# A change to a kernel

A Trainium2 kernel in raw Bass. Each change is traced through the code before it is run; then its result is given, and at the end why.

## The kernel

This version passes the check below. Parts that the changes do not touch are left out, as marked.

~~~python
import concourse.bass as bass
from concourse import mybir
from contextlib import ExitStack
N = 6250
D = 256
NE = 106250
P = 128
NT = -(-N // P)
NP = NT * P
LAST = N - (NT - 1) * P
U = 7
VR = 4
# ... lines 13 to 15 left out
KC = D // P
ROW1 = D + 4
Q = 4
# ... lines 19 to 24 stand in the diff
NGR = NC // Q
AHEAD = 4
BEHIND = 5
# ... lines 28 to 30 left out
HIGH = NP // LOW
NPW = NP + W
# ... lines 33 to 36 left out
assert FIRST + LAP * NI + 4 + U <= NBT
# ... lines 38 to 41 left out
E1, F1 = 8, 1024
FC0, FC1 = F0 // P, F1 // P
CAP = -(-(5 * N) // (4 * E1))
RB = -(-CAP // P)
LASTR = CAP - (RB - 1) * P
HALF = (CAP + 1) // 2
DUMP = E1 * CAP
CLEAR = -(-DUMP // (16 * P))
GT = U * P
EM = E1 + 1
# ... lines 52 to 58 left out
UNITS = -(-NLT // 2)
# ... lines 60 to 62 left out
NGK = 124
GROUPS_OF = (NGR, NGR, NGK, NGK)
BEGIN = (0, NGR, 2 * NGR, 2 * NGR + NGK)
PACE = ((242, 7), (242, 7), (410, 3))
# ... lines 67 to 69 left out
READY = [ready_groups(pace, groups) for pace, groups in zip(PACE, GROUPS_OF)]
TAIL = min(t for t in range(NT) if READY[0][t] + AHEAD >= NGR)
EARLY = [{READY[layer][t] + AHEAD: t for t in range(TAIL)} for layer in range(3)]
assert all(g + 4 < NGR for g in EARLY[0] if EARLY[0][g] < TAIL - 1)
assert all(g + DOWN < NGR and g + UP + 1 < NGR for g in EARLY[1] if EARLY[1][g] < TAIL - 1)
assert NT - TAIL == 3 and all(len(early) == TAIL for early in EARLY)
assert all(READY[layer][TAIL - 1] + AHEAD + 2 == GROUPS_OF[layer] for layer in range(3))
# ... lines 77 to 82 left out
assert KEPT[204] == NGR + 2 and RS_ * Q * KV == 160
# ... lines 84 to 90 left out
assert MADE[NGK - 3 + 4] == UNITS + 1
EPS_LN = 1e-5
EPS_DEG = 1e-12
class Count:
    def __init__(self, sem, base=0):
        self.sem, self.base, self.k, self.i, self.per = sem, base, 0, None, 0
# ... lines 97 to 106 left out
    def check(self):
        assert self.k == self.per, (self.k, self.per)
# ... lines 109 to 111 left out
def gnn_ffn(nc, x, src, dst, edge_weight, W6, b6, W7, b7, Wp, bp, Wr, br, W1a, b1a, W2a, b2a, gamma, beta,
# ... lines 113 to 119 left out
    tab1 = nc.dram_tensor("tab1", [NP, ROW1], f32).ap()
    tab2 = nc.dram_tensor("tab2", [NP, D], f32).ap()
    tab3 = nc.dram_tensor("tab3", [NP, D], f32).ap()
    tab4 = nc.dram_tensor("tab4", [NP, D], f32).ap()
    slots_x = nc.dram_tensor("slots_x", [DUMP + NP, ROW1], f32).ap()
    before_y = nc.dram_tensor("before_y", [NP, D], f32).ap()
    meta_d = nc.dram_tensor("meta_d", [2, EC], f32).ap()
    degrees_d = nc.dram_tensor("degrees_d", [3, NP], f32).ap()
# ... lines 128 to 130 left out
    with ctx:
        def sb(name, shape, dt=f32):
            return ctx.enter_context(nc.sbuf_tensor(name, shape, dt))
        def sem(name):
            return ctx.enter_context(nc.semaphore(name))
        X = sb("X", [P, NT * D])
        ACC = sb("ACC", [P, (NT + 1) * D])
        WORK = sb("WORK", [P, 14912])
# ... lines 139 to 141 left out
        EW, NRM, BC = HSB[:, 0:EC], HSB[:, EC:2 * EC], HSB[:, 2 * EC:2 * EC + D]
        assert 2 * EC + D == 8 * D and KS == 18
# ... lines 144 to 171 left out
        IDB = sb("IDB", [P, 2 * RB], i32)
# ... lines 173 to 183 left out
        ZERO = sb("ZERO", [P, 1])
# ... lines 185 to 195 left out
        FILL = sb("FILL", [P, ROW1])
        GBS = sb("GBS", [P, E1])
        GSUM = sb("GSUM", [P, EM])
        B1S = sb("B1S", [P, 2 * FC0])
        B1L = sb("B1L", [P, E1 * FC1])
# ... lines 201 to 207 left out
        def carve(n):
            at[0] += n
            return ACC[:, at[0] - n:at[0]]
# ... lines 211 to 216 left out
        assert at[0] <= (NT + 1) * D
        SETS, SET = NGR // RS_, RS_ * Q * W
        EWO, SDG, SDG_END = ACC[:, 0:3 * NC], ACC[:, 2560:2560 + 3 * SET], 2560 + 3 * SET
        assert 3 * NC <= 2560 <= 2 * EC + EC
        ROWS = [WORK[:, j * ROW1:(j + 1) * ROW1] for j in range(RS_ * Q)]
# ... lines 222 to 227 stand in the diff
        assert RS_ * Q * ROW1 + NPW <= 14912
        WB, WC = WBC[:, 0:KC * D], WBC[:, KC * D:2 * KC * D]
        WG = WBC[:, 0:KC * DG]
# ... lines 231 to 238 left out
        assert NS > AHEAD
# ... lines 240 to 258 left out
        BOUND = WORK[0:1, RS_ * Q * ROW1 + NPW:RS_ * Q * ROW1 + NPW + NGR]
        LATE = WORK[0:1, RS_ * Q * ROW1 + NPW + NGR:RS_ * Q * ROW1 + NPW + NGR + 2]
        assert RS_ * Q * ROW1 + NPW + NGR + 2 <= 14912
# ... lines 262 to 267 left out
        assert 1680 + 5 * BM <= 3520
# ... lines 269 to 275 left out
        assert 580 + 2 * UNITS <= 2 * KC * D and KC * DG <= 580 and 4 * UNITS <= EC and 3 * NG <= 673 and 2 * (NLT + 2 * NL) <= 4 * D
# ... lines 277 to 282 left out
        assert KB + 4032 <= 13376 and KB + 3480 + NK <= 13376 and KB + 2640 + NC <= KB + 3480 and 13964 + NC <= 14912
        assert KB >= RS_ * Q * ROW1 + 4 * D
        META_K = WORK[:, 13056:13056 + 2 * EC]
        GMIN_K, GMAX_K = WBC[:, 0:NG], WBC[:, NG:2 * NG]
        EXF_K = ACC[0:1, (NT - 1) * D + NG:(NT - 1) * D + 2 * NG + 1]
        SPT_K = ACC[0:1, (NT - 1) * D:(NT - 1) * D + NG].bitcast(i32)
        assert 2 * NG + 1 <= 2 * D and NGK <= NG
        REL_K, INT_K = EW[:, 0:EC], NRM[:, 0:EC].bitcast(i32)
        ENDS_K = PRD[:, 0:2 * NB]
        XG = [WORK[:, RS_ * Q * ROW1 + k * D:RS_ * Q * ROW1 + (k + 1) * D] for k in range(2)]
# ... lines 293 to 300 left out
        PA = WORK[:, RK * Q * D:RS_ * Q * ROW1]
# ... lines 302 to 310 left out
        assert D2 >= 11520 + D and D2 + 6 * D <= 13312 and D3 + 3 * D <= 13888 and 3 * D <= 4 * D
        assert 3200 + 4 * D == 11 * PD == RS_ * Q * ROW1 - RK * Q * D and 13888 + 2 * PD <= 14912
        assert 3 * Q * P <= 6 * D and 2 * Q * P <= 4 * D and KS == 18 and len(PIECES) == PARTED
# ... lines 314 to 320 left out
        B2P = ACC[:, 0:2 * D]
        H1 = WORK[:, 0:FC1 * CAP]
        XT1 = WORK[:, 7824:7824 + KC * CAP]
        YS = WORK[:, 9780:9780 + 2 * RB * D]
        W1L = ACC[:, 0:2 * KC * F1]
        W2L = ACC[:, 4096:4096 + 2 * FC1 * D]
        RBF = ACC[:, 8192:8192 + 2 * RB * ROW1]
# ... lines 328 to 330 left out
        WGT = MV[:, 0:2 * RB]
        NX = NT * E1
# ... lines 333 to 336 left out
        NY = E1 * (NT + len(GROUPS))
# ... lines 338 to 344 left out
        assert GZ <= 13120 and GZ + NX + 2 * NY + 2 * D <= 14912
        RING = [WORK[:, u * ROW1:(u + 1) * ROW1] for u in range(RL)]
        RINGS = WORK[:, 0:RL * ROW1].rearrange("p (u d) -> p u d", d=ROW1)
        assert RL * ROW1 <= 8960
# ... lines 349 to 355 left out
        s_kc, s_ks = sem("kept_edges_chosen"), sem("kept_edges_moved")
        s_hsl, s_parts = sem("first_rows_loaded"), sem("first_rows_in_parts")
        s_uo, s_ub, s_uc = sem("unit_onehots_ready"), sem("unit_counts_ready"), sem("unit_counts_copied")
# ... lines 359 to 368 stand in the diff
        s_xin, s_xtp, s_xt = sem("tile_in"), sem("tile_transposed"), sem("transposed_tile_copied")
        s_mm, s_od, s_stg = sem("product_ready"), sem("product_taken"), sem("tile_stored")
        s_st = [sem(f"stores_of_batch_{k}") for k in range(2)]
        s_put = sem("tile_staged")
        s_free, s_tick = sem("groups_summed"), sem("ticks")
        s_row = [sem(f"rows_gathered_{q}") for q in range(RS_)]
        s_rx = [sem(f"first_rows_or_token_rows_gathered_{q}") for q in range(PX)]
        s_sel, s_mx = sem("selection_ready"), sem("selection_more")
        s_p, s_pe = sem("sums_ready"), sem("sums_more")
# ... lines 378 to 400 left out
        s_ei, s_eo = sem("gate_exp_input"), sem("gate_exp_done")
        s_oh, s_cum, s_ix = sem("choices_ready"), sem("positions_summed"), sem("slots_known")
        s_sct = [sem(f"batches_scattered_{k}") for k in range(RL // U)]
        s_lw = [sem(f"expert_loaded_{k}") for k in range(2)]
        s_1t, s_1x, s_1u = sem("rows_transposed"), sem("rows_copied"), sem("up1_product")
        s_1h, s_1d, s_1y = sem("hidden1_ready"), sem("down1_product"), sem("y_taken")
        s_ys = [sem(f"blocks_scattered_{k}") for k in range(2)]
        s_xg, ALL_RX = s_rx[0:U], 16 * Q * 2
        s_idb, s_sum, s_out, s_by = sem("tokens_known"), sem("block_final"), sem("out_stored"), sem("rows_stored")
        s_dv = sem("vector_steps")
        dve = Count(s_dv)
        block = ctx.enter_context(nc.Block())
        TAB1, TAB2, TAB3, TAB4 = range(4)
        NU = 2 * FC0 * 2
# ... lines 415 to 440 stand in the diff
            else:
                engine.wait_ge(s_row[slot_of(layer, g)], 16 * Q * (turn_of(layer, g) // RS_ + 1))
        def per_tile(v, width):
            return v.rearrange("p (t a) -> p t a", a=1).to_broadcast([P, NT, width])
        def by_expert(v):
            return v.rearrange("p (t e) -> p t e", e=E1)
        def by_block(v):
            return v.rearrange("p (c n) -> p c n", c=KC)
        def window_count(engine, g):
            return nc.values_load_multi_w_load_instructions(
                EXTRA[0:1, bass.ds(g, 1)], engines=(engine,), min_val=0, max_val=NP // W,
# ... lines 452 to 455 left out
        def sums(t):
            return ACC[:, t * D:(t + 1) * D]
# ... lines 458 to 467 left out
        def stores_before(k, b):
            return 16 * sum(((NT + 1 - b) // 2 if j in (TAB2, TAB4) else U * (4, 3)[b]) for j in range(k))
# ... lines 470 to 479 left out
        def counts_of(v, j):
            first, end = GROUPS[j]
            return v[:, E1 * (U * first + j):E1 * (U * end + j + 1)]
        def slots_of(v, j):
            return counts_of(v, j).rearrange("p (e s) -> p s e", e=E1)
# ... lines 485 to 490 left out
        def load_edges(engine, into, edges):
            nb, blk = NE // (P * P), P * P
            rr, tail = (NE - nb * blk) // P, NE % P
            engine.dma_start(into[:, 0:nb * P].rearrange("p (k j) -> p k j", j=P),
                             edges[0:nb * blk].rearrange("(k p j) -> p k j", p=P, j=P)).then_inc(s_e, 16)
            engine.dma_start(into[0:rr, nb * P:nb * P + P],
                             edges[nb * blk:nb * blk + rr * P].rearrange("(p j) -> p j", j=P)).then_inc(s_e, 16)
            engine.dma_start(into[rr:rr + 1, nb * P:nb * P + tail],
# ... lines 499 to 508 left out
        assert NGK * 4 // 3 >= 3 * (NT + KC + 3)
# ... lines 510 to 512 left out
        def _(sp):
# ... lines 514 to 519 left out
            def load_chunk_ends(into):
                sp.dma_start(into.rearrange("p (r c) -> p r c", r=2),
                             meta_d.rearrange("(a r) c -> a r c", a=1).to_broadcast([P, 2, EC])).then_inc(s_metal, 16)
# ... lines 523 to 551 left out
            def store_tiles(k, tab):
                for t in range(NT):
                    if 2 <= t <= TAIL:
                        tile_landed(k, t - 2)
                    if t == TAIL:
# ... lines 557 to 563 stand in the diff
                sp.sem_inc(s_stg, NT - TAIL)
            redone = sp.alloc_register("redone_rows")
            sp.reg_mov(redone, 1)
# ... lines 567 to 578 left out
            for sb_t, dr in ((BA, b6), (BC, bp), (GAM, gamma), (BET, beta)):
                sp.dma_start(sb_t[:, :], dr.rearrange("(a d) -> a d", a=1).to_broadcast([P, D])).then_inc(s_par, 16)
            sp.dma_start(GBS[:, :], gate_b.rearrange("(a d) -> a d", a=1).to_broadcast([P, E1])).then_inc(s_par, 16)
            sp.dma_start(WRS[:, :].rearrange("p (k e) -> p k e", k=KC),
                         Wr.rearrange("(k p) e -> p k e", p=P)).then_inc(s_par, 16)
            sp.dma_start(GWS[:, :].rearrange("p (k e) -> p k e", k=KC)[:, :, 0:E1],
# ... lines 585 to 590 left out
            sp.dma_start(tab1_v[:, :, D:ROW1], DOX[:, :].rearrange("p (h c) -> p h c", c=4)).then_inc(s_dost, 16)
            sp.dma_start(ends_d, DST[:, 0:NC]).then_inc(s_metad, 16)
            sp.wait_ge(s_const, 14)
            for k in range(CLEAR):
                sp.dma_start(slots_x[k * 16 * P:(k + 1) * 16 * P, :].rearrange("(t p) d -> p t d", p=P),
                             FILL[:, :].rearrange("p (a d) -> p a d", a=1).to_broadcast([P, 16, ROW1])).then_inc(s_zf, 16)
            with nc.allow_non_contiguous_dma(reason="8192 elements, once"):
                for e in range(E1):
# ... lines 599 to 613 stand in the diff
            store_redone(tab2)
            sp.wait_ge(s_sums, 1)
            for sb_t, dr in ((WB, W7), (WC, Wp)):
# ... lines 617 to 637 left out
            for k, e in enumerate(chosen):
                sp.dma_start(W2S[:, k * FC0 * D:(k + 1) * FC0 * D].rearrange("p (k f) -> p k f", k=FC0),
                             W2a[bass.ds(e, 1), :, :].rearrange("e (k p) f -> p (e k) f", p=P)).then_inc(s_fl, 16)
                sp.dma_start(B2P[:, k * D:(k + 1) * D], b2a[bass.ds(e, 1), :].to_broadcast([P, D])).then_inc(s_fl, 16)
# ... lines 642 to 650 left out
            for sb_t, dr in ((BA, g1), (BB, g2)):
                sp.dma_start(sb_t[:, :], dr.rearrange("(a d) -> a d", a=1).to_broadcast([P, D])).then_inc(s_w, 16)
# ... lines 653 to 661 left out
            for t in range(NT):
                if t:
                    sp.wait_ge(s_own, 16 * t)
                if t >= BK:
                    sp.wait_ge(s_free, 4 + BEGIN[3] + t - BK + RS_ + 2)
                sp.dma_start(FT[t % BK], tab4[t * P:(t + 1) * P, :]).then_inc(s_own, 16)
            def load_expert(e):
# ... lines 669 to 673 left out
                sp.dma_start(B2L[k][:, :], b2[e:e + 1, :].to_broadcast([P, D])).then_inc(s_lw[k], 16)
# ... lines 675 to 686 left out
            for e in range(E1):
                k = e % 2
                if e >= 2:
                    sp.wait_ge(s_1y, RB * (e - 1))
                if e:
                    load_expert(e)
                for r0, r1, rows in PARTS:
                    sp.dma_start(RBF[0:rows, (k * RB + r0) * ROW1:(k * RB + r1) * ROW1]
                                 .rearrange("p (r d) -> p r d", d=ROW1),
# ... lines 696 to 698 left out
        def _(po):
            for tile, value in ((IDN, 0.0), (ONE, 1.0), (EPSL, EPS_LN), (EPSD, EPS_DEG), (ZERO, 0.0), (VALID, 1.0)):
                po.memset(tile[:, :], value).then_inc(s_const, 1)
            po.memset(FILL[:, 0:D], 0.0).then_inc(s_const, 1)
            po.memset(FILL[:, D:ROW1], float(N)).then_inc(s_const, 1)
            po.memset(DIB_END, 0.0).then_inc(s_const, 1)
            po.memset(GWS[:, :].rearrange("p (k e) -> p k e", k=KC)[:, :, E1:EM], -1.0 / D).then_inc(s_const, 1)
# ... lines 706 to 714 left out
            def gather_edges(layer, tab, width):
                for g in range(GROUPS_OF[layer]):
                    m = turn_of(layer, g)
                    if layer == 2 and g < RK:
                        po.wait_ge(s_free, 4 + BEGIN[2])
# ... lines 720 to 732 stand in the diff
                            out=rows[:, 0:width], out_offset=None, in_=tab[:, :],
                            in_offset=bass.IndirectOffsetOnAxis(ap=SRC[:, c:c + 1].bitcast(u32), axis=0))\
                            .then_inc(landed, 16)
# ... lines 736 to 740 left out
            def gather_wide(tab, width):
                with po.If(window_count(ENG.Pool, NG) > 0):
                    with po.Fori(0, NGR) as g:
                        with po.If(window_count(ENG.Pool, g) > 0):
                            hold(s_ri, po.snap(turn))
                            for k in range(Q):
                                po.indirect_dma_start(
                                    out=ROWS[k][:, 0:width], out_offset=None, in_=tab[:, :],
# ... lines 749 to 755 left out
            po.memset(DEGROW, 0.0).then_inc(s_accz, 1)
# ... lines 757 to 767 left out
            po.wait_ge(s_dost, 16)
            po.wait_ge(s_span, 1)
            gather_edges(0, tab1, ROW1)
            gather_wide(tab1, ROW1)
            table_stored(TAB2)
# ... lines 773 to 782 left out
            po.iota(E8I.bitcast(i32), pattern=[[0, NT], [1, E1]], base=0, channel_multiplier=0).then_inc(s_nid, 1)
            gather_edges(3, tab4, D)
            gather_wide(tab4, D)
            po.wait_ge(s_zf, 16 * CLEAR)
# ... lines 787 to 793 left out
            def tokens(n):
                rows = min(P, CAP - n % RB * P)
                col = n // RB % 2 * RB + n % RB
# ... lines 797 to 799 left out
            for n in range(E1 * RB + BEHIND):
                if n < E1 * RB:
                    rows, which = tokens(n)
                    po.wait_ge(s_idb, n // RB + 1)
# ... lines 804 to 807 left out
                if n >= BEHIND:
                    m = n - BEHIND
                    rows, which = tokens(m)
                    col = m // RB % 2 * RB + m % RB
                    po.wait_ge(s_sum, m + 1)
                    po.indirect_dma_start(out=out[:, :], out_offset=which, in_=YS[0:rows, col * D:(col + 1) * D],
                                          in_offset=None, bounds_check=N - 1, oob_is_err=False)\
                        .then_inc(s_ys[m // RB % 2], 16)
            for k in range(2):
                po.wait_ge(s_ys[k], 16 * RB * (E1 // 2))
        @block.tensor
        def _(pe):
            pe.wait_ge(s_const, 14)
            pe.wait_ge(s_e, 144)
            for a, blk in ((0, E_SF), (2, E_W), (1, E_DF)):
                if a < 2:
# ... lines 824 to 899 left out
            def early_turn(layer, t):
                pe.wait_ge(s_free, 4 + BEGIN[layer] + READY[layer][t])
# ... lines 902 to 915 left out
            def early_product(layer, t):
                pe.wait_ge(s_ft, NT * layer + t + 1)
                if 0 < t <= TAIL:
                    if layer:
                        pe.wait_ge(s_a5, t)
                    else:
                        pe.wait_ge(s_put, NT * TAB2 + t)
# ... lines 923 to 1017 left out
            def sum_edges(layer):
                early = EARLY[layer] if layer < 3 else {}
                for g in range(GROUPS_OF[layer]):
# ... lines 1021 to 1023 left out
                    else:
                        pe.wait_ge(s_sel, BEGIN[layer] - NGR + g + 1)
                    if layer == 1 and g >= 3:
                        pe.wait_ge(s_free, 4 + BEGIN[1] + g - 2)
                    if layer >= 2 and g >= 2:
                        pe.wait_ge(s_free, 4 + BEGIN[layer] + g - 1)
                    product(SEL[g % NS], rows_of(layer, g), bank_of(layer, g)).then_inc(s_p, 1)
# ... lines 1031 to 1072 left out
                with pe.If(window_count(ENG.PE, NG + (layer < 3)) > 0):
                    with pe.Fori(0, NGR) as g:
                        extra = window_count(ENG.PE, g)
                        with pe.If(extra > 0):
# ... lines 1077 to 1079 left out
                            with pe.Fori(0, extra):
                                pe.wait_ge(s_mx, pe.snap(more))
                                product(SELX, ROWS[0:Q], 0).then_inc(s_pe, 1)
# ... lines 1083 to 1093 left out
            pe.wait_ge(s_put, NT * (TAB2 + 1))
# ... lines 1095 to 1163 left out
            def positions(j):
                a, b = 0, E1 * (U * (GROUPS[j][1] - GROUPS[j][0]) + 1)
# ... lines 1166 to 1195 left out
            def turn_block(e, r):
                k, rows = e % 2, min(P, CAP - r * P)
                if r >= BK:
                    pe.wait_ge(s_1x, RB * e + r - BK + 1)
                for c in range(KC):
                    last = pe.transpose(PS[r % BK][:, c * P:c * P + rows],
                                        RBF[0:rows, (k * RB + r) * ROW1 + c * P:(k * RB + r) * ROW1 + (c + 1) * P],
# ... lines 1203 to 1205 left out
            for r in range(RB):
                turn_block(0, r)
            for e in range(E1):
                k = e % 2
                pe.wait_ge(s_1x, RB * (e + 1))
# ... lines 1211 to 1221 left out
                for r in range(RB):
# ... lines 1223 to 1225 left out
                    if e or r >= BK:
                        pe.wait_ge(s_1y, RB * e + r - BK + 1)
# ... lines 1228 to 1235 left out
                    if not r and e + 1 < E1:
                        pe.wait_ge(s_lw[1 - k], 80 * ((e + 1) // 2 + 1))
                    for v in range(r + 1 if r else 0, min(r + 2, RB)):
                        if e + 1 < E1:
                            turn_block(e + 1, v)
        @block.scalar
        def _(ac):
# ... lines 1243 to 1263 left out
            ac.activation(weight_columns[:, :, 0:1], EW[:, 0:NC].rearrange("p (c a) -> p c a", a=1), ACT.Copy)\
                .then_inc(s_ewo, 1)
            ac.activation(weight_columns[:, :, 1:2], ONE[:, 0:1].rearrange("p (c a) -> p c a", a=1)
                          .to_broadcast([P, NC, 1]), ACT.Copy).then_inc(s_ewo, 1)
            for b in range(NBT):
# ... lines 1269 to 1271 left out
                for j in range(HB - PB):
                    k, c = b % 2 * HB + j, HB * b + j
                    last = ac.activation(LOWW[:, k * LOW:(k + 1) * LOW], LO[:, k * LOW:(k + 1) * LOW], ACT.Copy,
# ... lines 1275 to 1279 left out
                i, step = divmod(b - FIRST - LAP - 4, LAP)
                if 0 <= i < NI and step < U:
                    if not step:
                        ac.wait_ge(s_nmx, i + 1)
# ... lines 1284 to 1290 stand in the diff
            def roots(g):
                h = slice(Q * (g % 4), Q * (g % 4 + 1))
                ac.wait_ge(s_prd, g + 1)
                ac.activation(DRT[:, h], PRD[:, h], ACT.Sqrt, bias=EPSD[:, :]).then_inc(s_dr, 1)
            def scale_selection(g):
                ac.wait_ge(s_nm, g + 1)
                for j in range(Q):
                    part = SEL[g % NS][:, j * P:(j + 1) * P]
                    last = ac.activation(part, part, ACT.Copy, scale=NRM[:, Q * g + j:Q * g + j + 1])
                last.then_inc(s_scl, 1)
            def copy_early(layer, t):
# ... lines 1302 to 1304 left out
                ac.activation(early_ft(layer, t), early_f(t), ACT.Copy).then_inc(s_ft, 1)
            def rectify(t):
                ac.wait_ge(s_u2, t + 1)
                if 2 <= t < TAIL + 2:
                    ac.wait_ge(s_stg, NT * TAB2 + t - 1)
                ac.activation(staged(TAB2, t), early_p(t), ACT.Relu).then_inc(s_put, 1)
# ... lines 1311 to 1313 left out
                scale_selection(g)
            for g in range(NGR):
                if g + 3 < NGR:
# ... lines 1317 to 1322 stand in the diff
                    rectify(EARLY[0][g - 4])
            rectify(TAIL - 1)
            for t in range(TAIL, NT):
# ... lines 1326 to 1338 left out
            def clear_sums():
                for first, end in ((0, U), (U, NT + 1)):
                    ac.activation(ACC[:, first * D:end * D], ZERO[:, :].to_broadcast([P, (end - first) * D]), ACT.Copy)\
                        .then_inc(s_accz, 1)
# ... lines 1343 to 1355 left out
            def scale_chosen(g):
                ac.wait_ge(s_sel, g + 1)
                for j in range(Q):
                    part = SEL[g % NS][:, j * P:(j + 1) * P]
                    last = ac.activation(part, part, ACT.Copy, scale=NRM[:, Q * g + j:Q * g + j + 1])
# ... lines 1361 to 1390 left out
            def copy_rows(i):
                for u in range(U):
                    t = U * i + u
                    ac.wait_ge(s_xtp, t + 1)
                    ac.activation(by_block(XT0)[:, :, u * P:(u + 1) * P], by_block(slot_t(t)), ACT.Copy)\
# ... lines 1396 to 1427 left out
            def stage_scaled(t):
# ... lines 1429 to 1431 left out
                ac.activation(staged(TAB4, t), HIDDEN[t % 3], ACT.Copy, scale=NRV[:, t:t + 1]).then_inc(s_put, 1)
            def copy_unit(layer, n):
# ... lines 1434 to 1437 left out
                ac.activation(UNC[i][n % 3], UNP, ACT.Copy).then_inc(s_uc, 1)
# ... lines 1439 to 1468 left out
            def copy_last(t):
# ... lines 1470 to 1472 left out
                ac.activation(FT[t % BK], slot_f(t), ACT.Copy).then_inc(s_ft, 1)
            def square(t):
# ... lines 1475 to 1477 left out
                ac.activation(SQD[t % 2], X[:, t * D:(t + 1) * D], ACT.Square, bias=LG[:, t * EM + E1:(t + 1) * EM],
# ... lines 1479 to 1492 left out
            def exponents(j):
                a, b = U * GROUPS[j][0] * E1, U * GROUPS[j][1] * E1
                ac.wait_ge(s_ei, j + 1)
                ac.activation(TA[:, a:b], TA[:, a:b], ACT.Exp).then_inc(s_eo, 1)
            for g in range(NGK):
# ... lines 1498 to 1500 left out
                for k in gates_of(g):
                    n, turn = divmod(k, 3)
                    if turn == 1 and n < NT + KC:
# ... lines 1504 to 1506 left out
                        ac.activation(XG[n % 2], slot_n(n), ACT.Copy).then_inc(s_lc, 1)
            ac.wait_ge(s_gate, NT + KC + 1)
            ac.activation(LG, PS[6][:, 0:NT * EM], ACT.Copy).then_inc(s_lc, 1)
            for c in range(KC):
                ac.activation(WG[:, c * DG + D:(c + 1) * DG], slot_g(NT + c), ACT.Copy).then_inc(s_lc, 1)
            ac.activation(GSUM[:, :], slot_g(NT + KC), ACT.Copy).then_inc(s_lc, 1)
# ... lines 1513 to 1529 left out
            for e in range(E1):
                for r in range(RB):
                    ac.wait_ge(s_1t, RB * e + r + 1)
# ... lines 1533 to 1535 left out
                    ac.activation(by_block(XT1)[:, :, r * P:r * P + rows],
                                  by_block(PS[r % BK][:, 0:D])[:, :, 0:rows], ACT.Copy)\
                        .then_inc(s_1x, 1)
                if e:
                    ac.wait_ge(s_1d, RB * e)
                else:
                    ac.wait_ge(s_b1, 16 * E1)
# ... lines 1543 to 1549 left out
        def _(ve):
# ... lines 1551 to 1574 left out
            ve.sem_inc(s_free, 4)
# ... lines 1576 to 1607 left out
            def onehots(into, values, b, width, n):
                return ve.tensor_tensor(
                    into[:, b % 2 * HB * width:(b % 2 * HB + n) * width].rearrange("p (j n) -> p j n", n=width),
                    PLACES[:, 0:width].rearrange("p (a n) -> p a n", a=1).to_broadcast([P, n, width]),
                    values[:, HB * b:HB * b + n].rearrange("p (j a) -> p j a", a=1).to_broadcast([P, n, width]),
# ... lines 1613 to 1672 left out
            step(ve.tensor_tensor(REL.rearrange("p (g k) -> p g k", k=Q), dst_4,
                                  GMIN.rearrange("p (g a) -> p g a", a=1).to_broadcast([P, NG, Q]), ALU.subtract))
# ... lines 1675 to 1715 left out
            def select(into, places):
                return ve.tensor_tensor(
                    by_window(into), PLACES[:, 0:W].rearrange("p (a n) -> p a n", a=1).to_broadcast([P, Q, W]),
                    by_edge(places).to_broadcast([P, Q, W]), ALU.is_equal)
            def by_place(v):
                return v.rearrange("p (j n) -> p j n", n=P)
            def place(into, places):
                return ve.tensor_tensor(
                    by_place(into), PLACES.rearrange("p (a n) -> p a n", a=1).to_broadcast([P, Q, P]),
                    by_edge(places).to_broadcast([P, Q, P]), ALU.is_equal)
            def weight_places(into, g):
                return ve.tensor_tensor(by_place(into), by_place(into), by_edge(edges(NRM, g)).to_broadcast([P, Q, P]),
# ... lines 1728 to 1731 left out
            def degrees_of(into, chosen, first):
                return ve.tensor_tensor(
                    by_window(into), by_window(chosen),
                    DIB[:, bass.ds(first, W)].rearrange("p (a n) -> p a n", a=1).to_broadcast([P, Q, W]), ALU.mult)
            def sum_of(into, weighted):
                return ve.tensor_reduce(into, by_window(weighted), AX.X, ALU.add)
            def add_half(h, upper, spot):
                half = slice(P // 2, P) if upper else slice(0, P // 2)
                rows = ACC[half, bass.ds(spot, D)]
# ... lines 1741 to 1752 left out
            def redo_products(layer):
                with ve.Fori(0, NT) as t:
                    chained(ve.tensor_copy(REDO, ACC[:, ts(t, D)]))
# ... lines 1756 to 1770 left out
            def redo_third():
# ... lines 1772 to 1776 left out
                with ve.Fori(0, NT) as t:
                    x_t = X[:, ts(t, D)]
                    chained(ve.tensor_copy(REDO, ACC[:, ts(t, D)]))
# ... lines 1780 to 1820 left out
            def wide_groups(layer):
                with ve.If(window_count(ENG.DVE, NG + (layer < 3)) > 0):
                    if layer in (0, 2):
                        ve.wait_ge(s_put, NT * (TAB4 + 1 if layer else TAB2 + 1))
                        ve.wait_ge(s_stg, NT * (TAB4 + 1 if layer else TAB2 + 1))
# ... lines 1826 to 1871 left out
            def wide_norms(g, base, extra):
# ... lines 1873 to 1885 left out
                chained(ve.tensor_tensor(by_edge(PRD[:, 0:Q]), by_edge(d), DEGO[:, 0:Q, D:D + 1], ALU.mult))
                ve.sem_inc(s_rp, 1)
                hold(s_rs, ve.snap(zr))
                ve.reg_add(zr, zr, 1)
# ... lines 1890 to 1896 stand in the diff
            def invert(g):
                ve.wait_ge(s_dr, g + 1)
                step(ve.reciprocal(quad(DRI, g), quad(DRT, g)))
            def weigh(g):
                ve.tensor_tensor(edges(NRM, g), quad(DRI, g), edges(EW, g), ALU.mult).then_inc(s_nm, 1)
            def sum_weighted():
# ... lines 1903 to 1920 left out
                for g in range(NGR):
# ... lines 1922 to 1932 left out
                        settle()
                        weigh(g + 2)
                    if n < NGR:
# ... lines 1936 to 1942 stand in the diff
                    if n < NGR:
                        step(sum_of(quad(DIE, n), DEGS))
                    ve.sem_inc(s_free, 1)
# ... lines 1946 to 1967 left out
            def choose_unit(layer, n):
# ... lines 1969 to 1972 left out
                ve.tensor_tensor(LOH[i][n % 2].rearrange("p (j n) -> p j n", n=P),
                                 PLACES.rearrange("p (a n) -> p a n", a=1).to_broadcast([P, 2, P]),
                                 by_edge(S_LOW[:, lists]).to_broadcast([P, 2, P]), ALU.is_equal).then_inc(s_uo, 1)
                ve.scalar_tensor_tensor(UNH[i][n % 2].rearrange("p (j n) -> p j n", n=LW),
                                        PLACES_2.rearrange("p (a n) -> p a n", a=1).to_broadcast([P, 2, LW]), 1.0,
                                        by_edge(S_CODE[:, lists]).to_broadcast([P, 2, LW]),
# ... lines 1979 to 2002 left out
            def sum_edges(layer, between, tail=None):
                def choose(g):
                    place(SEL[g % NS], edges(DST, g)).then_inc(s_sel, 1)
                groups, begin = GROUPS_OF[layer], BEGIN[layer]
# ... lines 2007 to 2013 left out
                for g in range(groups):
                    spot = spots_of(g)
                    if layer != 2 and not g:
                        ve.wait_ge(s_accz, 3 if layer == 1 else 5)
                    ve.wait_ge(s_p, begin + g + 1)
                    add_sums(bank_of(layer, g), spot).then_inc(s_free, 1)
# ... lines 2020 to 2029 left out
                    ve.wait_ge(s_free, 4 + begin + g + 1)
# ... lines 2031 to 2036 left out
            def degree_selection(b):
                return ve.tensor_tensor(
                    SDG[:, b % 12 * HB * W:(b % 12 + 1) * HB * W].rearrange("p (j n) -> p j n", n=W),
                    PLACES[:, 0:W].rearrange("p (a n) -> p a n", a=1).to_broadcast([P, HB, W]),
                    by_edge(REL[:, HB * b:HB * (b + 1)]).to_broadcast([P, HB, W]), ALU.is_equal)
            def add_degrees(sums, first):
                nodes = DEGROW[:, bass.ds(first, W)]
# ... lines 2044 to 2061 left out
            ve.wait_ge(s_accz, 1)
# ... lines 2063 to 2104 left out
            ve.wait_ge(s_cld, 32)
# ... lines 2106 to 2221 left out
            def starts_of_tiles():
# ... lines 2223 to 2225 left out
                step(ve.tensor_tensor(by_group[0], by_group[1], by_group[2][:, :, 0:1].to_broadcast([P, NGR, Q]),
# ... lines 2227 to 2437 left out
            def list_first():
                lists = by_pair(PAIRS_S)[:, 0:2 * UNITS, :]
                nodes, codes = EW[:, 0:2 * UNITS], EW[:, 2 * UNITS:4 * UNITS]
                whole, places = (NRM[:, k * UNITS:(k + 2) * UNITS].bitcast(i32) for k in (0, 2))
# ... lines 2442 to 2471 left out
            def windows_of_kept(n):
# ... lines 2473 to 2475 left out
                if n == 0:
# ... lines 2477 to 2485 left out
                    step(ve.tensor_tensor(REL_K.rearrange("p (g k) -> p g k", k=Q), ends_4,
                                          GMIN_K.rearrange("p (g a) -> p g a", a=1).to_broadcast([P, NG, Q]), ALU.subtract))
# ... lines 2488 to 2561 left out
            def add_biases(i):
                ve.wait_ge(s_xtp, U * (i + 1))
                y, x7 = (v.rearrange("p (u d) -> p u d", d=D) for v in (HID[i % 2][:, :], X[:, U * i * D:U * (i + 1) * D]))
                for v, other in ((y, BC), (x7, BET)):
                    step(ve.tensor_tensor(v, v, other[:, :].rearrange("p (a d) -> p a d", a=1)
                                          .to_broadcast([P, U, D]), ALU.add))
# ... lines 2568 to 2677 left out
            def prepare_gating(g):
                if RS_ <= g < RS_ + NT:
                    t = g - RS_
                    ve.wait_ge(s_own, 16 * (t + 1))
                    ve.wait_ge(s_free, 4 + BEGIN[3] + g + 1)
# ... lines 2683 to 2693 left out
                for k in range(2):
                    ends = RESET[k][:, 0:E1 * (U * (k + 1) + 1)].rearrange("p (e s) -> p s e", e=E1)[:, 0:1, :]
                    step(ve.memset(ends, 0.0))
                settle()
                step(ve.tensor_scalar(PA, E8, -1.0, float(E1), ALU.mult, ALU.add))
# ... lines 2699 to 2703 left out
            def by_tile(v, t0, t1):
                return v[:, t0 * E1:t1 * E1].rearrange("p (t e) -> p t e", e=E1)
            def by_logit(t0, t1):
                return LG[:, t0 * EM:t1 * EM].rearrange("p (t e) -> p t e", e=EM)
            def spread(v, t0, t1):
                return v[:, t0:t1].rearrange("p (t a) -> p t a", a=1).to_broadcast([P, t1 - t0, E1])
            def choose(j):
                t0, t1 = (U * i for i in GROUPS[j])
                ve.wait_ge(s_n6, GROUPS[j][1])
                lg, ta, oh = by_logit(t0, t1)[:, :, 0:E1], by_tile(TA, t0, t1), chosen_of(OH, j)
                sums_8, bias_8 = (v.rearrange("p (a e) -> p a e", a=1).to_broadcast([P, t1 - t0, E1])
                                  for v in (GSUM[:, 0:E1], GBS[:, :]))
# ... lines 2716 to 2731 left out
                step(ve.tensor_scalar(IXF[:, t0:t1], IXF[:, t0:t1], -1.0, float(E1), ALU.mult, ALU.add))
# ... lines 2733 to 2738 left out
                ve.tensor_tensor_scan(counts_of(CUM, j), RESET[(t1 - t0) // U - 1][:, 0:E1 * (t1 - t0 + 1)],
                                      counts_of(OH, j), 0.0, ALU.mult, ALU.add).then_inc(s_oh, 1)
            def place_tokens(j):
# ... lines 2742 to 2747 left out
                ve.tensor_tensor(counts_of(CU, j), gate_of(j)[:, 256:256 + E1 * (t1 - t0 + 1)],
# ... lines 2749 to 2771 left out
            def scales(i):
# ... lines 2773 to 2776 left out
                ve.tensor_tensor(NMR[:, tk].rearrange("p (t a) -> p t a", a=1), by_logit(U * i, U * (i + 1))[:, :, E1:EM],
# ... lines 2778 to 2808 left out
                normalise(t)
            place_tokens(len(GROUPS) - 1)
            def tokens_of(e):
                k = e % 2
                ve.wait_ge(s_lw[k], 80 * (e // 2 + 1))
                if e >= 2:
                    ve.wait_ge(s_ys[k], 16 * RB * (e // 2))
                blocks = RBF[:, k * RB * ROW1:(k + 1) * RB * ROW1].rearrange("p (r d) -> p r d", d=ROW1)
                for into, c in ((IDB, D), (WGT, D + 1)):
                    col = into[:, k * RB:(k + 1) * RB].rearrange("p (r a) -> p r a", a=1)
                    for r0, r1, rows in PARTS:
                        last = ve.tensor_copy(col[0:rows, r0:r1, :], blocks[0:rows, r0:r1, c:c + 1])
                last.then_inc(s_idb, 1)
            for e in range(E1):
                k = e % 2
                tokens_of(e)
                for r in range(RB):
                    n = e * RB + r
                    rows, col = min(P, CAP - r * P), k * RB + r
# ... lines 2828 to 2863 left out
~~~

## The check

Each version is built for the chip and then run in the instruction-level simulator with its race detector on. The run must end, and the outputs must be finite and agree with the reference within bounds. A version can fail by a data race, a semaphore race, a deadlock, NaN or inf, wrong values, a read of memory that it has not written, or a refusal by the build. The simulator fills memory that was never written with NaN and refuses most reads of bytes that still belong to an earlier tile. The race detector takes semaphore waits and drains, with what follows from them, as order. Queue order serves between TensorE's matmuls and transposes, except in the row-tile case below; on another engine it does not order a compute instruction's write after an earlier compute instruction's read, whatever the distance. It also counts as data races, when nothing orders them, two engines on one PSUM bank and 32-partition quadrant, reads included; two matmuls from different row tiles of one tiling mode into one bank and quadrant; and two Pool instructions in which different Q7 cores both read or both write the same 16 partitions, the cores being counted from each operand's start partition. A wait on an engine's compute instruction covers its earlier compute instructions. Most reads of SBUF or PSUM bytes last written under another tensor's name are refused, padding included.

## Change 1, to the kernel above

~~~diff
--- before.py
+++ after.py
@@ -19,6 +19,7 @@
 RS_ = 8
 PX = (NT - 1) * D // (Q * ROW1)
 ROUND = RS_ + PX
+HEAD = 3
 PXT = -(-PX * Q * ROW1 // D)
 NB = -(-NE // (P * P))
 NC = -(-(-(-NE // P)) // 16) * 16
@@ -222,6 +223,10 @@
         DEGO = WORK[:, 0:RS_ * Q * ROW1].rearrange("p (j w) -> p j w", w=ROW1)
         ROWS_X = [X[:, j * ROW1:(j + 1) * ROW1] for j in range(PX * Q)]
         DEGO_X = X[:, 0:PX * Q * ROW1].rearrange("p (j w) -> p j w", w=ROW1)
+        HEAD_AT = (NT + 1) * D - HEAD * Q * ROW1
+        ROWS_H = [ACC[:, HEAD_AT + j * ROW1:HEAD_AT + (j + 1) * ROW1] for j in range(HEAD * Q)]
+        DEGO_H = ACC[:, HEAD_AT:(NT + 1) * D].rearrange("p (j w) -> p j w", w=ROW1)
+        assert HEAD_AT >= SDG_END
         DIB = WORK[:, RS_ * Q * ROW1:RS_ * Q * ROW1 + NPW]
         DIB_END = DIB[:, NP:NPW]
         DEGROW = DIB[0:3, :]
@@ -359,10 +364,10 @@
         s_ud, s_ut = sem("unit_products_done"), sem("tile_products_added")
         s_deg, s_cnt, s_root = sem("degrees_ready"), sem("counts_ready"), sem("count_roots_ready")
         s_din, s_dibd = sem("incoming_degrees_ready"), sem("degrees_spread")
-        s_cst, s_cld = sem("counts_stored"), sem("count_columns_loaded")
+        s_rh, s_cld = sem("head_rows_gathered"), sem("count_columns_loaded")
         s_ewo, s_nmx = sem("weights_and_ones"), sem("negative_means_ready")
         s_hg, s_slo = sem("weighted_onehots_from_gpsimd"), sem("low_parts_ready")
-        s_dost, s_accz, s_zf = sem("degree_column_stored"), sem("sums_cleared"), sem("slots_cleared")
+        s_dost, s_accz, s_zf = sem("degrees_stored"), sem("sums_cleared"), sem("slots_cleared")
         s_sz = sem("first_sums_cleared")
         s_vb, s_sb = sem("variances_of_batch"), sem("deviations_of_batch")
         s_run, s_tot = sem("running_sums_ready"), sem("totals_and_route_logits")
@@ -415,26 +420,33 @@
         NU1 = FC1 * 2
         PARTS = ((0, RB - 1, P), (RB - 1, RB, LASTR))
         def in_x(layer, g):
-            return layer == 0 and g < 2 * ROUND and g % ROUND >= RS_
+            return layer == 0 and HEAD <= g < 2 * ROUND + HEAD and (g - HEAD) % ROUND >= RS_
+        def in_sums(layer, g):
+            return layer == 0 and g < HEAD
         def turn_of(layer, g):
-            n = BEGIN[layer] + g
+            n = BEGIN[layer] + g - HEAD
             return n % ROUND + n // ROUND * RS_ if n < 2 * ROUND else n - 2 * PX
         def group_of_turn(m):
-            return m % RS_ + m // RS_ * ROUND if m < 2 * RS_ else m + 2 * PX
+            return HEAD + (m % RS_ + m // RS_ * ROUND if m < 2 * RS_ else m + 2 * PX)
         TURNS = turn_of(1, NGR - 1) + 1
         def late_turn(layer, g):
             return divmod(BEGIN[layer] - BEGIN[2] + g, RK)
         def slot_of(layer, g):
             if layer >= 2:
                 return late_turn(layer, g)[1]
-            return g % ROUND - RS_ if in_x(layer, g) else turn_of(layer, g) % RS_
+            if in_sums(layer, g):
+                return g
+            return (g - HEAD) % ROUND - RS_ if in_x(layer, g) else turn_of(layer, g) % RS_
         def rows_of(layer, g):
             if layer >= 2:
                 return LATE_ROWS[slot_of(layer, g) * Q:(slot_of(layer, g) + 1) * Q]
-            return (ROWS_X if in_x(layer, g) else ROWS)[slot_of(layer, g) * Q:(slot_of(layer, g) + 1) * Q]
+            places = ROWS_H if in_sums(layer, g) else ROWS_X if in_x(layer, g) else ROWS
+            return places[slot_of(layer, g) * Q:(slot_of(layer, g) + 1) * Q]
         def wait_rows(engine, layer, g):
-            if in_x(layer, g):
-                engine.wait_ge(s_rx[slot_of(layer, g)], 16 * Q * (g // ROUND + 1))
+            if in_sums(layer, g):
+                engine.wait_ge(s_rh, 16 * Q * HEAD)
+            elif in_x(layer, g):
+                engine.wait_ge(s_rx[slot_of(layer, g)], 16 * Q * ((g - HEAD) // ROUND + 1))
             elif layer >= 2:
                 k, q = late_turn(layer, g)
                 engine.wait_ge(s_row[q], 16 * Q * (len(range(q, TURNS, RS_)) + k + 1))
@@ -557,7 +569,7 @@
                         tile_landed(k, t - 1)
                     sp.wait_ge(s_put, NT * k + t + 1)
                     sp.dma_start(tab[t * P:(t + 1) * P, 0:D], staged(k, t)).then_inc(s_st[t % 2], 16)
-                    if k == TAB2 and READY[0][t] <= 2 * ROUND < READY[0][min(t + 1, NT - 1)]:
+                    if k == TAB2 and READY[0][t] <= 2 * ROUND + HEAD < READY[0][min(t + 1, NT - 1)]:
                         load_rows_again()
                 for b in range(2):
                     sp.wait_ge(s_st[b], stores_before(k + 1, b))
@@ -599,15 +611,15 @@
                     sp.dma_start(B1L[:, e * FC1:(e + 1) * FC1], b1[e].rearrange("(f p) -> p f", p=P))\
                         .then_inc(s_b1, 16)
             sp.wait_ge(s_din, 1)
-            sp.dma_start(degrees_d, DEGROW[:, 0:NP]).then_inc(s_cst, 16)
-            sp.wait_ge(s_cst, 16)
+            sp.dma_start(degrees_d, DEGROW[:, 0:NP]).then_inc(s_dost, 16)
+            sp.wait_ge(s_dost, 32)
             sp.dma_start(DIB[:, 0:NP], degrees_d[0:1, :].to_broadcast([P, NP])).then_inc(s_dibd, 16)
             with nc.allow_non_contiguous_dma(reason="6272 elements, once"):
                 for into, k in ((CNT, 1), (LOOPS, 2)):
                     sp.dma_start(into[:, :], degrees_d[k:k + 1, :].rearrange("a (t p) -> p (a t)", p=P))\
                         .then_inc(s_cld, 16)
             def load_rows_again():
-                sp.wait_ge(s_free, 4 + 2 * ROUND)
+                sp.wait_ge(s_free, 4 + 2 * ROUND + HEAD)
                 sp.dma_start(X[:, 0:PXT * D].rearrange("p (t d) -> p t d", d=D),
                              x[0:PXT * P, :].rearrange("(t p) d -> p t d", p=P)).then_inc(s_x, 16)
             store_tiles(TAB2, tab2)
@@ -720,13 +732,13 @@
                     elif layer >= 2:
                         po.wait_ge(s_p, BEGIN[layer] + g - RK + 1)
                     elif in_x(layer, g):
-                        if g >= ROUND:
+                        if g >= ROUND + HEAD:
                             po.wait_ge(s_p, g - ROUND + 1)
-                    elif m >= RS_:
+                    elif not in_sums(layer, g) and m >= RS_:
                         po.wait_ge(s_p, group_of_turn(m - RS_) + 1)
-                    if layer == 0 and 2 <= g < ROUND:
+                    if layer == 0 and 2 <= g < ROUND + HEAD:
                         po.wait_ge(s_dp, RS_ * (g - 1))
-                    landed = (s_rx if in_x(layer, g) else s_row)[slot_of(layer, g)]
+                    landed = s_rh if in_sums(layer, g) else (s_rx if in_x(layer, g) else s_row)[slot_of(layer, g)]
                     for k, rows in enumerate(rows_of(layer, g)):
                         c = Q * g + k
                         po.indirect_dma_start(
@@ -1284,7 +1296,7 @@
                     normalise_first(U * i + step)
             ac.wait_ge(s_metad, 32)
             ac.wait_ge(s_hp, NBT)
-            ac.activation(ACC[:, SDG_END:(NT + 1) * D], ZERO[:, :].to_broadcast([P, (NT + 1) * D - SDG_END]), ACT.Copy)\
+            ac.activation(ACC[:, SDG_END:HEAD_AT], ZERO[:, :].to_broadcast([P, HEAD_AT - SDG_END]), ACT.Copy)\
                 .then_inc(s_sz, 1)
             ac.wait_ge(s_din, 1)
             ac.activation(ACC[:, 0:SDG_END], ZERO[:, :].to_broadcast([P, SDG_END]), ACT.Copy).then_inc(s_sz, 1)
@@ -1317,6 +1329,10 @@
                     roots(g + 3)
                 if g + 2 < NGR:
                     scale_selection(g + 2)
+                if g == HEAD - 3:
+                    ac.wait_ge(s_p, HEAD)
+                    ac.activation(ACC[:, HEAD_AT:(NT + 1) * D], ZERO[:, :].to_broadcast([P, (NT + 1) * D - HEAD_AT]),
+                                  ACT.Copy).then_inc(s_sz, 1)
                 if g in EARLY[0]:
                     copy_early(0, EARLY[0][g])
                 if g - 4 in EARLY[0]:
@@ -1890,7 +1906,7 @@
                 chained(ve.reciprocal(DRI[:, 0:Q], DRT[:, 0:Q]))
                 chained(ve.tensor_tensor(edges(NRM, g), DRI[:, 0:Q], edges(EW, g), ALU.mult))
             def multiply_degrees(g):
-                q, dego = slot_of(0, g), DEGO_X if in_x(0, g) else DEGO
+                q, dego = slot_of(0, g), DEGO_H if in_sums(0, g) else DEGO_X if in_x(0, g) else DEGO
                 wait_rows(ve, 0, g)
                 ve.tensor_tensor(by_edge(quad(PRD, g)), by_edge(quad(DIE, g)),
                                  dego[:, q * Q:(q + 1) * Q, D:D + 1], ALU.mult).then_inc(s_prd, 1)
@@ -1936,7 +1952,7 @@
                         step(degrees_of(DEGS, SELD, window_of(n)))
                         step(place(SEL[n % NS], edges(DST, n)))
                     if not g:
-                        ve.wait_ge(s_sz, 2)
+                        ve.wait_ge(s_sz, 3)
                     ve.wait_ge(s_p, g + 1)
                     step(add_sums(g % 4, spot))
                     settle()
~~~

### Trace

1. The diff, hunk by hunk.
- `HEAD = 3`: new constant.
- `HEAD_AT`, `ROWS_H`, `DEGO_H`: twelve row buffers in the tail of ACC.
- `s_cst` is replaced by `s_rh`; `s_dost` is renamed.
- `in_x`, `turn_of`, `group_of_turn`, `slot_of`, `rows_of`, `wait_rows` shift by HEAD; `in_sums` is new.
- `load_rows_again`: trigger and `s_free` wait shift by HEAD.
- The `degrees_d` store increments `s_dost`; SP waits for 32.
- `gather_edges`: waits shift; groups 0 to 2 land on `s_rh`.
- ScalarE: the first clear stops at HEAD_AT; a third clear waits on `s_p`, increments `s_sz`.
- `multiply_degrees` reads `DEGO_H` for g < 3.
- VectorE waits `s_sz` 3 instead of 2.

2. Numbers. NT = 49, ROW1 = 260, PX = 12288 // 1040 = 11, ROUND = 19, NC = 832, NGR = 208. ACC has 12800 columns, HEAD_AT = 12800 − 3120 = 9680, so the head rows cover columns 9680 to 12799. W is not printed, so SDG_END cannot be formed and the new assert cannot be evaluated. No tensor is added and the semaphore count is unchanged.

3. Slot mapping. Groups 0 to 2 use ROWS_H. g = 3..10 give turns 0..7; g = 11..21 use X slots 0..10 with wait 64; g = 22..29 give turns 8..15; g = 30..40 use X slots again with wait 128; g = 41 gives n = 38, turn 16. `group_of_turn` inverts this: 8 → 22, 16 → 41. Reuse: g = 22 waits `s_p` ≥ 4, the product of group 3, which held slot 0. g = 30 waits `s_p` ≥ 12, group 11, X slot 0. For g = 0, 1, 2, m = −11, −10, −9 is computed but `not in_sums` skips it. TURNS = 208 + 207 − 3 − 22 + 1 = 391, and 205 − 22 + 208 = 391 groups land on `s_row`, so the counts agree. The reload waits `s_free` ≥ 45, 41 groups, the last X group being 40.

4. `s_rh`. Twelve gathers give 192; `wait_rows` asks `16 * Q * HEAD` = 192, the full count, so no partial sum satisfies it.

5. `s_dost` now has two increments: the tab1 degree-column store (16) and the `degrees_d` store (16). SP's wait for 32 needs both in full. Pool still holds `po.wait_ge(s_dost, 16)` before `gather_edges(0, tab1, ROW1)`. Can the second DMA's increments meet that 16? The Trainium skill, "DMA: Bandwidth & Descriptors", states that completion is not FIFO per issuing engine and that two DMAs in flight on one semaphore can fill each other's count. The second DMA is issued after `sp.wait_ge(s_din, 1)`. It is harmless only if `s_din` follows Pool's passing of its wait.

6. What orders `s_din`? The gathers wait `po.wait_ge(s_dp, RS_ * (g - 1))` for 2 ≤ g, so they are paced by the degree products and run while the degree phase is in progress; `s_din` comes at its end. For the needed order the chain must run from Pool, after its wait, into the degree phase. `s_hg` ("weighted_onehots_from_gpsimd") is a Pool increment used in the counting phase, but its position lies in omitted lines 757 to 767, and its producer and the incrementer of `s_din` are not printed. In the printed lines, nothing Pool does after `po.wait_ge(s_dost, 16)` is waited on by `s_din`'s producer: `s_rh`, `s_rx`, `s_row` are consumed in `multiply_degrees` and the sums, which read DIE, built from DIB, which is loaded after `s_din`. So no printed line orders the second increment behind Pool's wait, nor does SP wait for the first 16 before issuing the second DMA. The wait for 16 can be met by different increments as far as the printed code shows.

7. First writes into ACC[9680:12800]. In the printed lines, the gathers for g = 0, 1 wait only on `s_dost` 16 and `s_span` 1. What used those bytes before? `carve` hands out ACC up to `at[0] <= (NT + 1) * D`. The old clear of this range waited `ac.wait_ge(s_metad, 32)` and `ac.wait_ge(s_hp, NBT)`, the latter of which marks earlier users somewhere in SDG_END..12800: the histogram products. Pool's printed waits contain neither. Whether the carved regions reach column 9680 is in omitted lines 211 to 216; the diff asserts only against SDG_END. A data race here stays possible and unproven.

8. Third clear, deadlock question. `g == HEAD - 3` is g = 0. ScalarE has by then issued the prologue's `scale_selection`, `roots(3)` and `scale_selection(2)`, then waits `s_p` ≥ 3. PE's products 0, 1, 2 need scaled selections 0..2; the printed `s_free` waits in `sum_edges` apply to layers 1 and up, and layer 0 uses banks `g % 4`, so three products need no freed bank. VectorE at g = 0 runs `weigh(g + 2)` before `ve.wait_ge(s_sz, 3)`, giving `s_nm` = 3. `roots(3)` waits `s_prd` ≥ 4: `multiply_degrees(3)` has to come before the `s_sz` wait. The prologue ends with scaling 0 and 1, and the loop does `roots(g + 3)`, which matches a VectorE call of `multiply_degrees(g + 3)` in omitted lines 1922 to 1932, ahead of the wait; the call itself is not printed. `place(SEL[n % NS], ...)` precedes the wait too. Group 2's gather needs `s_dp` ≥ 8, from the earlier phase. No cycle appears in printed lines.

9. Third clear against readers. PE's reads of ROWS_H are covered by `s_p` ≥ 3. VectorE's reads of `DEGO_H` for groups 0..2 increment `s_prd`; ScalarE's `roots(3)` waited `s_prd` ≥ 4, covering them. The sums into those columns follow `s_sz` ≥ 3, the full count of three ScalarE increments, so the cleared values are in place before `add_sums`.

10. Gather pacing. The range extends to g = 21, asking `s_dp` ≥ 160 against 136 before (g = 18). With `SETS = NGR // RS_` = 26 sets of 8, a per-group count reaches 208; the incrementer is not printed. The first gather into ROWS now waits 16 and the first into X waits 80, later than before, so earlier users of WORK and X are covered at least as well.

11. Operands. The gather destinations are SBUF slices of ACC, 260 wide, matching tab1; reads use the name ACC, written by the gathers. The activation writes 3120 fp32 columns in SBUF, a legal form.

12. Weighing. Index arithmetic, `s_rh`, `s_sz` and the reload close. Two suspicions remain: the unguarded first writes into ACC's tail (step 7), depending on unseen extents, and the shared `s_dost` (steps 5, 6), where the printed code leaves Pool's wait for 16 unordered against a new increment of 16. The second rests on printed lines and does not depend on data, though an unseen chain from Pool to `s_din` could close it. The forecast is a semaphore race on `s_dost`.

Verdict before the run: it fails with a semaphore race (chance of passing: 40 in 100).

### Result

The version failed with a semaphore race.

~~~text
SemaphoreRace: SP (I-204) increments semaphore 139:degrees_stored from 16 to 32 and is not ordered after Pool (I-1502)'s wait for it >= 16, which can be met by SP (I-188) (incremented it to 16) and also by this update: on hardware the wait may pass after either.
~~~

## Trying a fix

Steps 5 and 6 found this fault. Semaphore 139 is `s_dost`, I-188 the tab1 column store reaching 16, and I-204 the `degrees_d` store reaching 32; I-1502 is Pool's wait for 16. The repair orders the second increment after the first by an SP wait, without needing another semaphore.

~~~diff
--- before.py
+++ after.py
@@ -612,4 +612,5 @@
                         .then_inc(s_b1, 16)
             sp.wait_ge(s_din, 1)
+            sp.wait_ge(s_dost, 16)
             sp.dma_start(degrees_d, DEGROW[:, 0:NP]).then_inc(s_dost, 16)
             sp.wait_ge(s_dost, 32)
~~~

SP issues `degrees_d` only after the column store has given its full 16, so Pool's wait can no longer be met by the second store's increments; ordering behind the counted increments suffices. The column store is already issued and waits on nothing of SP's, so no deadlock arises, and no semaphore is added. The remaining risk is step 7: the first gathers into ACC from `HEAD_AT` may race with earlier users of that tail in left-out lines. Chance of passing: 72 in 100.

The patched version passed the check.

The run confirms that the added wait ends the semaphore race, and it reported no other fault; the patched version was not run on a chip. The patch cures the fault and keeps the whole change, the semaphore freed for `s_rh` included. It gives up at most an overlap of the two stores.

## Why change 1 failed

The message gives half of the rule: an increment that a wait did not count is safe when it is ordered after that wait. For a `>=` wait, as here, it is also safe when it is ordered after the increments which the wait counted, and it races only when it is ordered after neither. The added `sp.wait_ge(s_dost, 16)` supplies the second order and leaves Pool's passing of its own wait free. In the earlier kernel the wait for 16 was safe because `s_dost` had one printed increment, while `s_cst` counted the `degrees_d` store.

The Trainium skill, "DMA: Bandwidth & Descriptors", says DMA completion is not FIFO per issuing engine and two DMAs in flight on one semaphore can fill each other's count; in the failing version Pool could then gather rows before their degree column lands. Whether both stores can be in flight together there on a chip turns on the left-out chain behind `s_din` and was not run.

The trace in hindsight. Steps 5 and 6 decided it. Step 5 goes too far in one sentence, "It is harmless only if `s_din` follows Pool's passing of its wait": order after the counted 16 serves as well, which step 6 allows for and the patched version uses.

Step 3 holds one false figure: for g = 0, 1, 2, `turn_of` has n = −3, −2, −1, so n % 19 = 16, 17, 18 and n // 19 = −1, which gives m = 8, 9, 10, not −11, −10, −9. These values meet `m >= RS_`, so the `not in_sums` test is what skips the wait; the step's conclusion stands and the slip does not bear on the fault.

Step 6 rested on left-out lines, the producers of `s_hg` and `s_din`; the message settles that no chain there orders I-204 after Pool's wait. Steps 2, 7, 8 and 10 also rested on left-out lines. The run reached the simulator, so step 2's assert against SDG_END held. The patched version keeps the early gathers into ACC columns 9680 to 12799 and the third clear as the change wrote them, and it passed with the race detector on. So step 7's suspicion of a data race did not come true in the check, and neither did the deadlock that step 8 looked for. Which left-out lines order the earlier users of those columns stays unseen.

To carry over. When a change merges two DMA semaphores into one, list every wait on the surviving semaphore, on every engine. A wait below the new total needs the added increment ordered after that wait, or after the increments it counts; a wait for the first full count before the second DMA is issued gives the latter.
